# A change to a kernel

A Trainium2 kernel in raw Bass. Each change is traced through the code before it is run; then its result is given, and at the end why.

## The inputs

From the reference program:

~~~python
kernel_name = 'mk_adj_ffn_d4_adj_256_16a8cf'
~~~

The reference program's inputs, by name, type and shape:

~~~text
x: float32 [2708, 256]
adj: float32 [2708, 2708]
L0_gnn_W: float32 [256, 512]
L0_ffn_router_w: float32 [32, 256]
L0_ffn_router_b: float32 [32]
L0_ffn_W1: float32 [32, 256, 64]
L0_ffn_b1: float32 [32, 64]
L0_ffn_W2: float32 [32, 64, 256]
L0_ffn_b2: float32 [32, 256]
L1_gnn_W1: float32 [256, 256]
L1_gnn_b1: float32 [256]
L1_gnn_W2: float32 [256, 256]
L1_gnn_b2: float32 [256]
L1_gnn_W3: float32 [256, 256]
L1_gnn_b3: float32 [256]
L1_gnn_g1: float32 [256]
L1_gnn_be1: float32 [256]
L1_gnn_g2: float32 [256]
L1_gnn_be2: float32 [256]
L1_gnn_g3: float32 [256]
L1_gnn_be3: float32 [256]
L1_ffn_gate_w: float32 [256, 8]
L1_ffn_gate_b: float32 [8]
L1_ffn_W1: float32 [8, 256, 512]
L1_ffn_b1: float32 [8, 512]
L1_ffn_W2: float32 [8, 512, 256]
L1_ffn_b2: float32 [8, 256]
L2_gnn_W_proj: float32 [256, 256]
L2_gnn_b_proj: float32 [256]
L2_gnn_W_gcn: float32 [256, 256]
L2_gnn_b_gcn: float32 [256]
L2_ffn_Wg: float32 [256, 8]
L2_ffn_bg: float32 [8]
L2_ffn_bias: float32 [8]
L2_ffn_W1: float32 [8, 256, 512]
L2_ffn_b1: float32 [8, 512]
L2_ffn_W2: float32 [8, 512, 256]
L2_ffn_b2: float32 [8, 256]
L3_gnn_Wm: float32 [256, 256]
L3_gnn_al: float32 [64]
L3_gnn_ar: float32 [64]
L3_ffn_sW1: float32 [256, 256]
L3_ffn_sb1: float32 [256]
L3_ffn_sW2: float32 [256, 128]
L3_ffn_sb2: float32 [128]
L3_ffn_sW3: float32 [128, 256]
L3_ffn_sb3: float32 [256]
L3_ffn_eW1: float32 [4, 256, 128]
L3_ffn_eb1: float32 [4, 128]
L3_ffn_eW2: float32 [4, 128, 64]
L3_ffn_eb2: float32 [4, 64]
L3_ffn_eW3: float32 [4, 64, 256]
L3_ffn_eb3: float32 [4, 256]
L3_ffn_gW: float32 [256, 4]
L3_ffn_gb: float32 [4]
~~~

## The kernel

This version passes the check below. Parts that the changes do not touch are left out, as marked.

~~~python
from contextlib import ExitStack
import numpy as np
import concourse.bass as bass
from concourse import mybir
F32 = mybir.dt.float32
F16 = mybir.dt.float16
ALU = mybir.AluOpType
ACT = mybir.ActivationFunctionType
AX = mybir.AxisListType
N = 2708
D = 256
P = 128
KT = -(-N // P)
NP = KT * P
FT = D // P
CH = 6
CW = 452
NC = CH * CW
HALF = NC // 2
CPH = CH // 2
LAST = N - (KT - 1) * P
SHORT = 32
BLOCKS = 2 * KT - 1
AT = 11
ORDER = [*range(AT), KT - 1, *range(AT, KT - 1)]
PR = KT // 2
LN_EPS = 1e-5
HEADS, HF = 4, 64
THIRD = 2 * CW
TOPK_ROWS = 700
# ... lines 31 to 49 left out
NCOLS = _at
# ... lines 51 to 61 left out
W3U = 3072
# ... lines 63 to 68 stand in the diff
        def sb(name, shape, dt=F32):
# ... lines 70 to 74 left out
        XX = sb("XX", [P, KT * D])
        R2 = sb("R2", [P, KT * (HS + D) // 2])
        BIG = sb("BIG", [P, 7 * SLOT + 2048])
# ... lines 78 to 81 left out
        XH = XX[:, 0:NP].bitcast(F16).rearrange("p (f n) -> p f n", f=FT)
        XL = XX[:, NP:2 * NP].bitcast(F16).rearrange("p (f n) -> p f n", f=FT)
        HAh = R2[:, 0:KT * HS // 2].bitcast(F16).rearrange("p (k d) -> p k d", d=HS)
        HAl = R2[:, KT * HS // 2:KT * (HS + D) // 2].bitcast(F16).rearrange("p (k d) -> p k d", d=D)
        HBh = XX[:, 0:KT * P].bitcast(F16).rearrange("p (k d) -> p k d", d=D)
        HBl = XX[:, KT * P:KT * D].bitcast(F16).rearrange("p (k d) -> p k d", d=D)
        def wide(t):
            return SHORT if t == KT - 1 else P
        def pflat(u, t, blocks):
            return BIG[:, u * SLOT:(u + 1) * SLOT].bitcast(F16)[:, 0:blocks * wide(t)]
        def pslot(u, t=0):
            return pflat(u, t, 2 * KT).rearrange("p (h k c) -> p h k c", h=2, k=KT)
        def aslot(u, t=0):
            return BIG[:, u * SLOT:u * SLOT + KT * wide(t)].rearrange("p (k c) -> p k c", k=KT)
# ... lines 96 to 113 left out
        cols = sb("cols", [P, NCOLS])
        rowhl = sb("rowhl", [64, NROWS], F16)
        bghl = sb("bghl", [64, D], F16)
# ... lines 117 to 127 left out
        ones16 = sb("ones16", [64, 512], F16)
# ... lines 129 to 134 left out
        which = sb("which", [P, 2 * KT], F16)
# ... lines 136 to 159 left out
        ps = ctx.enter_context(nc.psum_tensor("ps", [P, 8, 512], F32))
        scratch = nc.dram_tensor("adj_split", (KT, P, 2 * KT * P), F16).ap()
        q_dram = nc.dram_tensor("attention_rows", (HEADS, NP), F32).ap()
        adj_top = nc.dram_tensor("adj_top", (NP, NP), F32).ap()
        xrows = nc.dram_tensor("rows_split", (NP, 2 * D), F16).ap()
# ... lines 165 to 170 stand in the diff
        ln_sd = R2[:, 8 * CW:10 * CW].rearrange("p (u n) -> p u n", u=2)
# ... lines 172 to 181 left out
        def work(at, n, dt=F32):
# ... lines 183 to 188 left out
        hl = work(3072, 512, F16).rearrange("p (u t n) -> p u t n", u=2, t=4)
# ... lines 190 to 217 left out
            def end(self, n):
                return self[n], self.base[n] + self.totals[n]
            def wait(self, eng, n, count):
                if count > 0:
                    eng.wait_ge(self[n], self.base[n] + count)
        class Own:
            def __init__(self, name):
                self.sem, self.n = sem(name), 0
            def inc(self, op):
                op.then_inc(self.sem, 1)
                self.n += 1
                return self.n
        dv, ac, po = Own("dve_own"), Own("act_own"), Own("pool_own")
# ... lines 231 to 244 left out
        LC.done = [(LC["ld"], 16 * len(small)), (LC["v"], CONST_DVE)]
# ... lines 246 to 294 left out
            def __init__(self, src, hi, lo, n, width):
                self.src, self.hi, self.lo, self.n, self.width = src, hi, lo, n, width
                self.base, self.other = wblocks[0], others[0] // 4
                wblocks[0] += n
                self.done = [(WS["lo"], wblocks[0])]
# ... lines 300 to 321 left out
            def __init__(self, i, hi, lo, n):
                self.i, self.parts, self.n, self.done = i, (hi, lo), n, []
            def sp(self, sp, sem):
                for c in range(4):
                    at = slice(c * self.n // 4, (c + 1) * self.n // 4)
                    for h in range(2):
                        sp.dma_start(self.parts[h][:, at], later[self.i - 1, h, :, at]).then_inc(sem, 16)
# ... lines 329 to 332 left out
        class LaterWeights:
            N = 4 * E1 * H1 // ST
# ... lines 335 to 339 left out
            def __init__(self):
                self.base = wblocks[0]
                wblocks[0] += self.N
                others[0] += self.N
# ... lines 344 to 350 left out
            def totals(self):
                return dict(**{n: 16 * len(range(u, self.N, 6)) for u, n in enumerate(self.LD)},
                            **{f"w{u}": 4 * self.N for u in range(4)})
# ... lines 354 to 374 left out
        NF = {0: 4 * E0 * H0, 1: 4 * E1 * H1, 2: 4 * E1 * H1}
        W = {0: Weights(io["w0"], WH, WLo, 4, WB)}
        F = {0: Weights(io["f0"], *fsplit(NF[0]), NF[0] // ST, ST)}
# ... lines 378 to 386 left out
        def root_act(act, q, n, s):
            k = ac.inc(act.activation(nrt[:, 5, q:q + n], mvt[:, q:q + n, 1], ACT.Ln, bias=eps[:, 0:1]))
            act.wait_ge(ac.sem, k)
            act.activation(nrt[:, 0, q:q + n], nrt[:, 5, q:q + n], ACT.Exp, scale=-0.5).then_inc(s["le"], 1)
        def root_pool(pool, q, n, s):
            k = po.inc(pool.tensor_scalar(nrt[:, 5, q:q + n], mvt[:, q:q + n, 1], LN_EPS, None, ALU.add))
            pool.wait_ge(po.sem, k)
            pool.tensor_tensor(nrt[:, 0, q:q + n], nrt[:, 5, q:q + n], mhalf[:, 0:n], ALU.pow).then_inc(s["le"], 1)
# ... lines 395 to 445 left out
        def last_rows(v, h, src, scale=None):
# ... lines 447 to 453 left out
            def __init__(self):
                self.st = Stage("seq", tx=PR, xe=PR, ag=PR, le=PR, rs=PR, y=PR, t=PR, xh=PR, xl=PR, mm=PR, xa=PR,
                                hh=PR, hl=PR)
                self.done = [self.st.end("hl")]
# ... lines 458 to 550 left out
        class C0:
# ... lines 552 to 606 left out
            def dve(self, v):
# ... lines 608 to 619 left out
                for i in range(PR + 5):
# ... lines 621 to 634 left out
                    if i < PR:
                        s.wait(v, "ta", i + 1)
                        for a in range(2):
                            k = stats(v, x[:, 2 * i + a, :], 2 * (i % 3) + a)
                    if i < PR:
# ... lines 640 to 651 stand in the diff
                m = LAST if t == KT - 1 else P
                k = dv.inc(v.scalar_tensor_tensor(x[0:m, t, :], yg2[0:m, t % 4, 0, :], sm[0:m, 0, t, :], x[0:m, t, :],
                                                  ALU.mult, ALU.add))
            v.wait_ge(dv.sem, k)
            for t in (2 * i, 2 * i + 1):
                m = LAST if t == KT - 1 else P
                op = v.scalar_tensor_tensor(x[0:m, t, :], yg2[0:m, t % 4, 1, :], sm[0:m, 1, t, :], x[0:m, t, :],
# ... lines 659 to 664 stand in the diff
            h2 = XX[:, 3072:5120].bitcast(F16).rearrange("p (u h m t c) -> p u h m t c", u=2, h=2, m=FT, t=4)
            def __init__(self, experts, before):
                n = 16 * (KT // 4)
                self.st = Stage("seq", d0=n + 16, d1=n + 16, d2=n, d3=n, ta=PR, ag=PR, le=PR, rs=PR, y=PR, t=PR, xh=PR, xl=PR,
                                fm=self.GR, th=self.GR, h2h=self.GR, h2l=self.GR, mm=PR, hh=PR, hl=PR)
                self.experts, self.before = experts, before
# ... lines 671 to 686 stand in the diff
                    n = self.tiles(g)
                    s.wait(pe, "xl", min(2 * g + 2, PR))
                    s.wait(pe, "th", g)
# ... lines 690 to 708 left out
                for i in range(PR + 8):
# ... lines 710 to 712 left out
                    if 0 <= i - 7 < PR:
# ... lines 714 to 719 stand in the diff
                b0 = _COLS["b_proj"]
                for i in range(PR + 9):
                    j = i - 8
                    if 0 <= j < PR:
                        s.wait(act, "mm", j + 1)
                        act.activation(HAh[:, pair(j), 0:D], bank2(6 + j % 2), ACT.Copy).then_inc(s["hh"], 1)
# ... lines 726 to 734 left out
                    if 0 <= j < PR and (j % 2 == 1 or j == PR - 1):
# ... lines 736 to 743 left out
                        s.wait(act, "th", g + 1)
                        s.wait(act, "mm", 2 * g - 2)
                        act.activation(self.h2[:, g % 2, 0, :, 0:n, :], self.th[:, :, 0:n * P].rearrange("p m (t c) -> p m t c", c=P),
                                       ACT.Copy).then_inc(s["h2h"], 1)
                    if 0 <= i - 1 < PR:
# ... lines 749 to 756 stand in the diff
# ... lines 757 to 802 left out
            def sp(self, sp):
                after(sp, self.experts, W[3])
                expert_rows(sp, self.st)
# ... lines 806 to 922 left out
        def fold_parts(pe, s, out, n, count, stop=True):
            s.wait(pe, "qs", count)
            return pe.matmul(out, fold[:, :], parts[:, 0:n], start=True, stop=stop)
        def stack_high(act, s, pr, a):
            act.wait_ge(ac.sem, ac.n)
            act.activation(pr[32:32 + LAST, 0, KT - 1, :], a[0:LAST, KT - 1, :], ACT.Copy).then_inc(s["hi"], 1)
        def stack_low(v, pr, a):
            return v.tensor_tensor(pr[64:64 + LAST, 0, KT - 1, :], a[0:LAST, KT - 1, :], pr[0:LAST, 0, KT - 1, :], ALU.subtract)
        class Rows:
            def __init__(self, E, w, rows):
                self.E, self.w, self.rows = E, w, rows
            @staticmethod
            def totals():
                return dict(pz=1, rs=KT, y=KT, rh=KT, rl=KT, xv=KT, lg=KT, **{f"sr{u}": 16 * len(range(u, KT, 3)) for u in range(3)})
# ... lines 937 to 972 left out
                v.tensor_tensor(row[:, t % 3, D:2 * D], yln[:, t % 4, :], row[:, t % 3, 0:D], ALU.subtract).then_inc(s["rl"], 1)
# ... lines 974 to 980 left out
        def statistics(v, s, t, q):
# ... lines 982 to 990 stand in the diff
                self.st = Stage("seq", **{f"d{4 + u}": 16 * len(range(u, KT, 3)) for u in range(3)},
                                **{f"w{u}": 16 * len(range(u, KT, 4)) for u in range(4)},
                                hi=KT, lo=KT, used=KT, ev=KT, ag=KT, le=KT, t=KT, zp=1, qp=1, qs=1, **Rows.totals())
# ... lines 994 to 999 left out
            def load(self, sp, t):
                s, o = self.st, ORDER[t]
                dst = aslot(4 + t % 3, o)
                cols = min(P, NC - o * P)
# ... lines 1004 to 1078 left out
            def dve(self, v):
# ... lines 1080 to 1098 left out
                for t in range(KT + 1):
# ... lines 1100 to 1102 left out
                    if t >= 1:
                        s.wait(v, "le", t)
                        newton(v, (t - 1) % 4, 1).then_inc(s["rs"], 1)
                    if t >= 2 and t + 2 < KT:
                        split(t + 2)
                    if t >= 1:
# ... lines 1109 to 1146 stand in the diff
            def right_first(self, m):
                return m > 2 and m % KT not in (0, AT - 1) and not self.right_later(m)
            def early(self, pe, j):
# ... lines 1150 to 1159 left out
            def pe(self, pe):
# ... lines 1161 to 1190 left out
                def turn_at(m):
                    if m < 2:
                        return ((2, 12), (3, 6))[m]
                    late, k = {AT - 2: (1, 14), AT - 1: (2, 9), AT: (2, 6), AT + 1: (1, 21)}.get(m % KT, (1, 16))
                    return m + late, k
                def linear_at(m):
                    if m < 2:
                        return ((3, 2), (3, 14))[m]
                    late, k = {AT - 2: (1, 20), AT - 1: (2, 15), AT: (2, 12), AT + 1: (2, 4), KT - 1: (1, 20)}.get(m % KT, (2, 2))
# ... lines 1200 to 1208 stand in the diff
                        short_tile(pe, s, n % 2, pr, h, l, D)
# ... lines 1210 to 1237 left out
            def act(self, act):
# ... lines 1239 to 1258 left out
                for i in range(3):
                    s.wait(act, "gm", i + 1)
# ... lines 1261 to 1274 stand in the diff
                    turned(m)
                    if m % KT in (AT - 2, KT - 1):
                        right(m)
                for t in range(KT + 2):
# ... lines 1279 to 1291 left out
                        rows.away(act, s, t - 2, 2 * KT)
# ... lines 1293 to 1298 stand in the diff
                names = [("g1", "be1"), ("g2", "be2"), ("g3", "be3")]
# ... lines 1300 to 1310 left out
                    v.tensor_tensor(nrow[:, t, :], nrow[:, t, :], etmp[:, m % 2, :], ALU.add).then_inc(s["ev"], 1)
# ... lines 1312 to 1328 left out
                def count(c):
                    v.wait_ge(s["d6"], s.at("d6") + 16 * c + 16)
                    rows32 = BIG[:, 6 * SLOT:7 * SLOT]
                    v.tensor_scalar(rows32, rows32, 0.0, None, ALU.is_gt, ALU.add, accum_out=cnt[:, c:c + 1]).then_inc(s["cb"], 1)
                for m in range(2 * KT):
# ... lines 1334 to 1341 left out
                    s.wait(v, "le", m + 1)
                    v.wait_ge(dv.sem, dv.inc(newton(v, q, 1, last=False)))
                    norm(m, q).then_inc(s["ny"], 1)
                    s.wait(v, "ny", m + 1)
                    s.wait(v, "xh", m + 1)
# ... lines 1347 to 1354 stand in the diff
                    m, q = 2 * KT + t, 4 + t % 4
# ... lines 1356 to 1363 left out
                    if t < KT:
                        s.wait(v, "le", 2 * KT + 2 * t + 1)
                        v.wait_ge(dv.sem, dv.inc(newton(v, q, 1, last=False)))
                        v.wait_ge(dv.sem, dv.inc(norm(m, q)))
                        o = ORDER[t]
                        v.wait_ge(dv.sem, dv.inc(v.tensor_tensor(x[:, o, :], x[:, o, :], nrow[:, o, :], ALU.add)))
                        statistics(v, s, t, t % 4)
                    if t:
# ... lines 1372 to 1384 stand in the diff
                self.freed = [self.st.end("used")]
# ... lines 1386 to 1406 stand in the diff
                        rows.turn(pe, s, t - 3, 0)
                        short_tile(pe, s, t % 2, pr, HAh, HAl, D)
                        rows.logits(pe, s, t - 3)
# ... lines 1410 to 1417 stand in the diff
                            pe.matmul(last, ones16[:, 0:P], bghl[:, :], start=False, stop=True).then_inc(s["used"], 1)
# ... lines 1419 to 1429 left out
            def pool(self, pool):
                s = self.st
                for t in range(KT + 1):
                    if t >= 1:
# ... lines 1434 to 1486 stand in the diff
                        o, c = ORDER[t - 1], D if t - 1 == AT else 0
                        v.scalar_tensor_tensor(x[:, o, :], ps[:, (t - 1) % 2, c:c + D], 0.0, x[:, o, :], ALU.max, ALU.add)\
                         .then_inc(s["ev"], 1)
                        s.wait(v, "ev", t)
                        statistics(v, s, t - 1, (t - 1) % 4)
# ... lines 1492 to 1501 stand in the diff
                        rows.bias_out(v, s)
        class Route:
            def __init__(self, i, E, kind, prod):
# ... lines 1505 to 1531 left out
            def pe(self, pe):
# ... lines 1533 to 1548 left out
                J = self.J
# ... lines 1550 to 1579 left out
                def link(op):
                    v.wait_ge(dv.sem, dv.inc(op))
# ... lines 1582 to 1699 left out
            def __init__(self, prod):
                self.st = Stage("deg", d=1, r=1, ok=1)
                self.done = [self.st.end("ok")]
# ... lines 1703 to 1715 left out
            def __init__(self, prod):
                self.st = Stage("many", mx=1, ar=1, ok=1)
                self.prod = prod
                self.done = [self.st.end("ok")]
# ... lines 1720 to 1751 left out
            def sp(self, sp):
                s = self.st
                for j in range(self.J):
                    s.wait(sp, "yo", j + 1)
                    sp.dma_start(ys_dram[j * P:(j + 1) * P, :], yo[:, j % 4, :]).then_inc(s[f"w{j % 4}"], 16)
# ... lines 1757 to 1853 left out
                    v.tensor_tensor(hl[:, u, 0:1, :], hact[:, u, 0:1, :], hh[:, u, 0:1, :], ALU.subtract).then_inc(s["lo"], 1)
# ... lines 1855 to 1864 left out
        class Experts:
            HT = H1 // P
            def __init__(self, i, b1, func, route):
                self.i, self.J, self.Q = i, TILES[E1], GROUPS[E1]
                J, Q = self.J, self.Q
# ... lines 1870 to 2018 left out
                    v.tensor_tensor(hl2[:, u, :, :], hact2[:, u, :, :], hh2[:, u, :, :], ALU.subtract).then_inc(s["lo"], 1)
# ... lines 2020 to 2035 left out
        class TopRows:
            BITS, STEP, REST = 31, 7, 6 + 24 + 3
            def __init__(self, name, before):
                self.st = Stage("top", ld=0, f=0, th=0, v=0, kp=0, tr=0, cp=0, st=0, go=0, ok=1)
                self.before = before
                self.done = [self.st.end("ok")]
            A, F, S, E, O = (BIG[:, i * NP:(i + 1) * NP] for i in range(5))
            X, Y = X2[:, 0:NP], X2[:, NP:2 * NP]
            def branch(self, eng):
                after(eng, *self.before)
                return eng.If(eng.value_load(many[0:1, 0:1], min_val=0, max_val=1) > 0)
            def sp(self, sp):
                s = self.st
                with self.branch(sp):
                    with sp.Fori(0, KT) as t:
                        sp.dma_start(self.A, io["adj"][dyn(t * P, P), :]).then_inc(s["ld"], 16)
                        sp.wait_ge(s["cp"], t + 1)
                        sp.sem_inc(s["go"], 1)
                        sp.dma_start(adj_top.rearrange("(k p) i -> p k i", p=P)[:, :, dyn(t * P, P)],
# ... lines 2055 to 2060 stand in the diff
                with self.branch(act):
# ... lines 2062 to 2067 stand in the diff
                    with pe.Fori(0, KT) as t:
                        pe.wait_ge(s["kp"], t + 1)
# ... lines 2070 to 2072 left out
                        mm.then_inc(s["tr"], 1)
            def dve(self, v):
                s = self.st
# ... lines 2076 to 2127 stand in the diff
                                q2=0, a0=0, a1=0, mk=0, pp=0, gg=0, used=0, ev=0, den=0, inv=0, out=0, nt=0, pad=0, al=0, sp=0, nm=0)
                self.before = before
                self.done = [(self.st["out"], 3 * 2)]
# ... lines 2131 to 2155 left out
                def link(op):
                    n[0] += 1
                    op.then_inc(self.scored, 1)
                    v.wait_ge(self.scored, n[0])
# ... lines 2160 to 2353 left out
            def dve(self, v):
                s = self.st
                links = [0]
                def link(op):
                    links[0] += 1
                    op.then_inc(s["v"], 1)
                    v.wait_ge(s["v"], links[0])
# ... lines 2361 to 2374 left out
                M = gm[:, 1, :].rearrange("p (o h) -> p o h", o=1).to_broadcast([P, KT, HEADS])
# ... lines 2376 to 2424 left out
            def __init__(self, gat):
                self.ln = Stage("seq", mean=CH, d=CH, sq=CH, var=CH, sd=2 * CH, rs=CH, nt=2 * CH, y=CH, hi=CH, lo=CH, d4=32)
                self.gate = Stage("seq", lg=CH, t=CH, xv=3, cw=3, fm=3, a=12, tr=CH, rh=CH, rl=CH, gb=1, gm=1)
                self.st = Stage("last", bc=CH, hm=9 * CH, ha=9 * CH, hw=2 * CH, hi=9 * CH, lo=9 * CH, yd=CH, ev=CH)
                self.gat = gat
# ... lines 2430 to 2569 left out
                def square(c):
                    u = c % 2
                    n.wait(act, "d", c + 1)
                    act.activation(self.sq_[:, u, :, :], self.d_[:, u, :, :], ACT.Square).then_inc(n["sq"], 1)
# ... lines 2574 to 2655 left out
                def link(op):
                    v.wait_ge(dv.sem, dv.inc(op))
# ... lines 2658 to 2679 left out
                    v.tensor_tensor(XL[:, :, chunk(c)], self.d_[:, c % 2, :, :], XH[:, :, chunk(c)], ALU.subtract).then_inc(n["lo"], 1)
# ... lines 2681 to 2715 left out
                        v.tensor_tensor(cwl[0:E, chunk(c)], ps[0:E, 5 - c % 2, 0:CW], cwh[0:E, chunk(c)], ALU.subtract).then_inc(g["rl"], 1)
# ... lines 2717 to 2739 left out
                        v.tensor_tensor(self.lo[:, i, :], src, self.hi[:, i, :], ALU.subtract).then_inc(s["lo"], 1)
# ... lines 2741 to 2769 left out
        p1 = P1(c0, e0, p0)
# ... lines 2771 to 2777 stand in the diff
# ... lines 2778 to 2782 left out
        def _(sp):
# ... lines 2784 to 2790 left out
            p1.sp(sp)
# ... lines 2792 to 2798 stand in the diff
# ... lines 2799 to 2802 left out
        def _(act):
# ... lines 2804 to 2859 left out
        def _(pe):
# ... lines 2861 to 2865 left out
            p1.pe(pe)
# ... lines 2867 to 2873 stand in the diff
# ... lines 2874 to 2890 left out
    adjT = np.zeros((NP, NC), f32)
# ... lines 2892 to 2900 left out
    for n, E, H in ((0, E0, H0), (1, E1, H1), (2, E1, H1)):
        w1 = i[f"L{n}_ffn_W1"].transpose(1, 0, 2).reshape(D, E * H)
        w2 = i[f"L{n}_ffn_W2"].reshape(E * H, D)
# ... lines 2904 to 2918 left out
        at = slice(e % 2 * H0, (e % 2 + 1) * H0)
# ... lines 2920 to 2946 left out
    io = {k[3:]: nc.dram_tensor(k, v.shape, mybir.dt.from_np(v.dtype), kind="ExternalInput").ap()
          for k, v in arrays.items()}
# ... lines 2949 to 2953 left out
~~~

## The check

Each version is built for the chip and then run in the instruction-level simulator with its race detector on. The run must end, and the outputs must be finite and agree with the reference within bounds. A version can fail by a data race, a semaphore race, a deadlock, NaN or inf, wrong values, a read of memory that it has not written, or a refusal by the build. The simulator fills memory that was never written with NaN and refuses most reads of bytes that still belong to an earlier tile.

## Change 1, to the kernel above

~~~diff
--- before.py
+++ after.py
@@ -63,6 +63,12 @@
 ST = 512
 SLOT = KT * P
 HS = D + 2
+RING = 4
+AHEAD = (0, 1, 2, 3, 5, 7, 9, 13, 15, 18)
+LATE = tuple(t for t in range(KT) if t not in AHEAD)
+SQUARES = tuple(4 * i + 2 for i in range(len(AHEAD)))
+COUNTS = tuple(m for m in range(2 * KT) if m % 6 in (1, 3)) + tuple(range(2 * KT + 2, 3 * KT, 3))
+assert len(COUNTS) == KT, COUNTS
 def build(nc, io):
     ctx = ExitStack()
     with ctx:
@@ -165,6 +171,7 @@
         ys_dram = nc.dram_tensor("expert_out", (2 * NP + P * JMAX, D), F32).ap()
         later = nc.dram_tensor("experts_split", (2, 2, P, 4 * E1 * H1), F16).ap()
         last = nc.dram_tensor("last_split", (2, P, W3U), F16).ap()
+        filtered = nc.dram_tensor("filter_split", (len(AHEAD), P, BLOCKS * P), F16).ap()
         DUMP = 2 * NP
         ln_d = R2[:, 0:4 * CW].rearrange("p (u f n) -> p u f n", u=2, f=FT)
         ln_sq = R2[:, 4 * CW:8 * CW].rearrange("p (u f n) -> p u f n", u=2, f=FT)
@@ -640,12 +647,14 @@
                         aggregates(v, s, i, k)
                     if 0 <= i - 1 < PR:
                         scales(v, s, i - 1)
-        def expert_rows(sp, s):
+        def expert_rows(sp, s, beside={}):
             src = ys_dram[0:2 * NP, :].rearrange("(a t p) n -> p a t n", a=2, p=P)
             for t in range(KT):
                 if t >= 4:
                     s.wait(sp, "ta", (t - 4) // 2 + 1)
                 sp.dma_start(yg2[:, t % 4, :, :], src[:, :, t, :]).then_inc(s[f"d{t % 4}"], 16)
+                if t in beside:
+                    beside[t]()
         def take_two(v, s, i):
             for t in (2 * i, 2 * i + 1):
                 v.wait_ge(s[f"d{t % 4}"], s.at(f"d{t % 4}") + 16 * (t // 4) + 16)
@@ -659,6 +668,7 @@
                                             ALU.mult, ALU.add)
             op.then_inc(s["ta"], 1)
         class C1:
+            BESIDE = PR - 2
             GR = -(-PR // 2)
             xg4 = XX[:, 0:2048].bitcast(F16).rearrange("p (u h f t c) -> p u h f t c", u=2, h=2, f=FT, t=4)
             th = XX[:, 2048:3072].rearrange("p (m n) -> p m n", m=FT)
@@ -671,16 +681,17 @@
                 self.done = [self.st.end("hl")]
             def tiles(self, g):
                 return 4 if 4 * g + 4 <= KT else KT - 4 * g
-            def sp(self, sp):
+            def sp(self, sp, filter):
                 after(sp, self.experts, W[2], *self.before)
-                expert_rows(sp, self.st)
+                expert_rows(sp, self.st, {6: lambda: filter.part_load(sp, 0), 9: lambda: filter.part_load(sp, 1),
+                                          12: lambda: filter.part_load(sp, 2), 15: lambda: filter.part_load(sp, 3)})
             def pool(self, pool):
                 s = self.st
                 after(pool, *self.before)
                 for i in range(PR):
                     s.wait(pool, "ag", i + 1)
                     root_pool(pool, 2 * (i % 3), 2, s)
-            def pe(self, pe):
+            def pe(self, pe, beside):
                 s = self.st
                 after(pe, self.experts, W[2], *self.before)
                 def project(g):
@@ -714,6 +725,8 @@
                         linear(i - 7)
                     if 0 <= i - 1 < PR:
                         turns(pe, s, i - 1, 2 + (i - 1) % 2)
+                    if i >= 10:
+                        beside.early(pe, i - 10)
             def act(self, act, filter):
                 s = self.st
                 after(act, *self.before)
@@ -749,8 +762,6 @@
                         normals(act, s, i - 1)
                     if i == PR + 2:
                         filter.tanh(act, 0)
-                    if i == PR + 5:
-                        filter.first_part(act, 0)
             def dve(self, v, filter):
                 s = self.st
                 after(v, *self.before)
@@ -982,9 +993,9 @@
             k = stats(v, x[:, ORDER[t], :], q)
             v.wait_ge(dv.sem, k)
             aggregate(v, q).then_inc(s["ag"], 1)
-        def zero_tail(pool, s):
-            s.wait(pool, "lo", AT - 2)
-            pool.memset(aslot(4 + AT % 3, KT - 1)[:, :, NC - (KT - 1) * P:SHORT], 0.0).then_inc(s["zp"], 1)
+        def zero_tail(pool, s, j=AT):
+            s.wait(pool, "lo", j - 2)
+            pool.memset(aslot(4 + j % 3, KT - 1)[:, :, NC - (KT - 1) * P:SHORT], 0.0).then_inc(s["zp"], 1)
         class P0:
             def __init__(self, flow):
                 self.rows = Rows(E0, 4 * D, ["router_b"])
@@ -1109,38 +1120,71 @@
                         rows.low(v, s, t - 1)
                     if t == 4:
                         rows.bias_out(v, s)
+        class Kept:
+            def __init__(self, *done):
+                self.done = list(done)
         class P1:
             def __init__(self, flow, free, kept):
                 self.rows = Rows(E1, 6 * D, ["gate_b"])
                 T3 = 3 * KT
-                self.st = Stage("seq", **{f"d{u}": 16 * T3 // 6 for u in range(6)}, d6=16 * KT, cb=KT,
+                F = len(AHEAD)
+                self.st = Stage("seq", **{f"d{u}": 16 * len(range(u, T3, RING)) for u in range(RING)}, d6=16 * KT, cb=KT,
+                                d5=16 * F, r=F, h2h=F, hi=F, lo=F, d4=16 * F,
                                 used=T3, e1=T3, ev=T3, ag=T3 + KT, le=T3 + KT, ny=2 * KT, xh=2 * KT, xl=2 * KT, sq=2 * KT, mm=2 * KT,
                                 hh=2 * KT, hl=2 * KT, t=T3, **LATER.totals(), dg=14, gm=4, gb=4, qp=3, qs=3, **Rows.totals())
                 self.flow, self.free, self.kept = flow, free, kept
                 self.H = [(HAh, HAl), (HBh, HBl), (HAh, HAl)]
                 self.done = [self.st.end(n) for n in ("sr0", "sr1", "sr2", "lg", "w0", "w1", "w2", "w3")]
                 self.ready = [self.st.end(n) for n in ("w0", "w1", "w2", "w3", "lg")]
-                self.freed = [self.st.end(n) for n in ("used", "rl", "cb", "w0", "w1", "w2", "w3")]
+                self.freed = [self.st.end(n) for n in ("used", "rl", "cb", "w0", "w1", "w2", "w3", "d4")]
                 self.counted = [self.st.end("cb")]
+                self.stored = Kept(self.st.end("d4"))
             def sp(self, sp):
                 s = self.st
                 after(sp, self.free, self.kept)
                 for n in range(3 * KT + 3):
-                    if n < 6:
-                        self.flow.st.wait(sp, "ta", (2, 4, 6, 8, 9, 10)[n])
-                    s.wait(sp, "used", n - 5)
-                    g = n - 2 * KT - 5
+                    if n < RING:
+                        self.flow.st.wait(sp, "ta", (2, 4, 6, 8)[n])
+                    s.wait(sp, "used", n - RING + 1)
+                    g = n - 2 * KT - RING + 1
                     if 0 <= g - 3 < LATER.GROUPS:
                         LATER.store(sp, s, g - 3)
                     if n < 3 * KT:
                         o = ORDER[n % KT]
-                        sp.dma_start(pflat(n % 6, o, BLOCKS), scratch[o][:, 0:BLOCKS * wide(o)]).then_inc(s[f"d{n % 6}"], 16)
+                        sp.dma_start(pflat(n % RING, o, BLOCKS), scratch[o][:, 0:BLOCKS * wide(o)]).then_inc(s[f"d{n % RING}"], 16)
                     if 0 <= g < LATER.GROUPS:
                         LATER.load(sp, s, g)
-                    if n == 2 or n % 3 == 2 and n > 5:
-                        c = max(n - 5, 0) // 3
-                        s.wait(sp, "cb", c)
-                        sp.dma_start(BIG[:, 6 * SLOT:7 * SLOT], io["adj"][c * P:(c + 1) * P, :]).then_inc(s["d6"], 16)
+                    for c in range(KT):
+                        if n == (COUNTS[c - 1] + 5 if c else 2):
+                            s.wait(sp, "cb", c)
+                            sp.dma_start(BIG[:, 6 * SLOT:7 * SLOT], io["adj"][c * P:(c + 1) * P, :]).then_inc(s["d6"], 16)
+                    for i in range(len(AHEAD) + 1):
+                        if n == (SQUARES[i - 1] + 7 if i else 3):
+                            s.wait(sp, "lo", i)
+                            if i < len(AHEAD):
+                                self.raw_load(sp, i)
+                            if i:
+                                sp.dma_start(filtered[i - 1], pflat(4, 0, BLOCKS)).then_inc(s["d4"], 16)
+            def raw_load(self, sp, i):
+                o = ORDER[AHEAD[i]]
+                src = io["adjT"].rearrange("(k p) i -> p k i", p=P)[:, :, o * P:(o + 1) * P]
+                sp.dma_start(aslot(5), src).then_inc(self.st["d5"], 16)
+            def filter_square(self, v, i):
+                self.st.wait(v, "d5", 16 * i + 16)
+                v.scalar_tensor_tensor(aslot(5), aslot(5), 0.0, aslot(5), ALU.max, ALU.mult).then_inc(self.st["r"], 1)
+            def filter_tanh(self, act, i):
+                self.st.wait(act, "r", i + 1)
+                act.activation(aslot(5), aslot(5), ACT.Tanh).then_inc(self.st["h2h"], 1)
+            def filter_high(self, act, i):
+                s = self.st
+                s.wait(act, "h2h", i + 1)
+                s.wait(act, "d4", 16 * i)
+                ac.inc(act.activation(pslot(4)[:, 0], aslot(5), ACT.Copy))
+                stack_high(act, s, pslot(4), aslot(5))
+            def filter_low(self, v, i):
+                self.st.wait(v, "hi", i + 1)
+                v.tensor_tensor(pslot(4)[:, 1, 0:KT - 1], aslot(5)[:, 0:KT - 1], pslot(4)[:, 0, 0:KT - 1], ALU.subtract)
+                stack_low(v, pslot(4), aslot(5)).then_inc(self.st["lo"], 1)
             @staticmethod
             def right_later(m):
                 return m in (1, 2) or m % KT in (AT, AT + 1, AT + 2)
@@ -1200,9 +1244,9 @@
                     return m + late, k
                 for n in range(2, T3):
                     p, t = n // KT, n % KT
-                    s.wait(pe, f"d{n % 6}", 16 * (n // 6) + 16)
+                    s.wait(pe, f"d{n % RING}", 16 * (n // RING) + 16)
                     s.wait(pe, "e1", n - 1)
-                    pr, (h, l) = pslot(n % 6, ORDER[t]), self.H[p]
+                    pr, (h, l) = pslot(n % RING, ORDER[t]), self.H[p]
                     if t == AT:
                         if p == 2:
                             rows.turn(pe, s, t - 3, 2 * KT)
@@ -1261,14 +1305,19 @@
                     act.activation(gbe[:, i, :, :].rearrange("p w n -> p (w n)"), ps[:, 5 + i, :], ACT.Copy).then_inc(s["gb"], 1)
                 s.wait(act, "gm", 4)
                 act.activation(bghl[0:1, :], ps[0:1, 4, 0:D], ACT.Copy).then_inc(s["gb"], 1)
+                act.preload_act_table_set("exp_and_others")
                 for m in range(2 * KT):
                     raw(m)
                     if self.right_first(m):
                         right(m - 1)
-                    s.wait(act, "ag", m + 1)
-                    root_act(act, m % 4, 1, s)
                     if m % KT == AT - 1:
                         parts_out(act, s, (m + 1) % 2, D, m // KT + 1)
+                    if m - 1 in SQUARES:
+                        self.filter_tanh(act, SQUARES.index(m - 1))
+                    if m - 2 in SQUARES:
+                        self.filter_high(act, SQUARES.index(m - 2))
+                    if m == 2 * KT - 1:
+                        act.preload_act_table_set("natural_log_exp_and_others")
                     high(m)
                     if self.right_later(m):
                         right(m - 1)
@@ -1293,6 +1342,9 @@
                     if 0 <= t - 2 < LATER.GROUPS:
                         LATER.high(act, s, t - 2)
             def pool(self, pool):
+                for m in range(2 * KT):
+                    self.st.wait(pool, "ag", m + 1)
+                    root_pool(pool, m % 4, 1, self.st)
                 LATER.low(pool)
             def dve(self, v):
                 s, rows = self.st, self.rows
@@ -1347,8 +1399,12 @@
                     v.tensor_tensor(row[:, m % 3, D:2 * D], nrow[:, t, :], row[:, m % 3, 0:D], ALU.subtract).then_inc(s["xl"], 1)
                     if self.right_later(m):
                         right(m - 1)
-                    if m % 3 == 1:
-                        count(m // 3)
+                    if m in COUNTS:
+                        count(COUNTS.index(m))
+                    if m in SQUARES:
+                        self.filter_square(v, SQUARES.index(m))
+                    if m - 2 in SQUARES:
+                        self.filter_low(v, SQUARES.index(m - 2))
                     if m % KT in (AT - 2, KT - 1):
                         right(m)
                 for t in range(KT + 1):
@@ -1372,13 +1428,15 @@
                         rows.low(v, s, t - 1)
                     if t == 5:
                         rows.bias_out(v, s)
-                    if t < KT and m % 3 == 1:
-                        count(m // 3)
+                    if t < KT and m in COUNTS:
+                        count(COUNTS.index(m))
         class P2:
             def __init__(self, flow, free, top):
                 self.rows = Rows(E1, 4 * D, ["bg", "bias"])
-                self.st = Stage("seq", **{f"d{4 + u}": 16 * len(range(u, KT, 3)) for u in range(3)}, r=KT, nn=KT, zp=1,
-                                hi=KT, lo=KT, used=KT, ev=KT, ag=KT, le=KT, t=KT, qp=1, qs=1, **Rows.totals())
+                L = len(LATE)
+                self.st = Stage("seq", **{f"d{4 + u}": 16 * len(range(u, L, 3)) for u in range(3)},
+                                **{f"d{u}": 16 * len([t for t in AHEAD if t % 4 == u]) for u in range(4)},
+                                r=L, nn=L, zp=1, hi=L, lo=L, used=KT, ev=KT, ag=KT, le=KT, t=KT, qp=1, qs=1, **Rows.totals())
                 self.flow, self.free, self.top = flow, free, top
                 self.done = [self.st.end(n) for n in ("sr0", "sr1", "sr2", "lg")]
                 self.ready = [self.st.end("lg")]
@@ -1386,21 +1444,51 @@
             def sp(self, sp):
                 s = self.st
                 after(sp, self.free, self.top)
+                def raw(src, j):
+                    s.wait(sp, "lo", j - 2)
+                    o = ORDER[LATE[j]]
+                    cols = min(P, NC - o * P)
+                    sp.dma_start(aslot(4 + j % 3, o)[:, :, 0:cols], src[:, :, o * P:o * P + cols]).then_inc(s[f"d{4 + j % 3}"], 16)
                 def loads(src):
                     src = src.rearrange("(k p) i -> p k i", p=P)
-                    for t in range(KT):
-                        s.wait(sp, "lo", t - 2)
-                        o = ORDER[t]
-                        cols = min(P, NC - o * P)
-                        sp.dma_start(aslot(4 + t % 3, o)[:, :, 0:cols], src[:, :, o * P:o * P + cols]).then_inc(s[f"d{4 + t % 3}"], 16)
+                    free = [(t - 3, 0, t) for t in AHEAD if t >= 4]
+                    free += [(LATE[j - 3] - 1 if j >= 3 else -3, 1, j) for j in range(len(LATE))]
+                    for _, late, i in sorted(free):
+                        if late:
+                            raw(src, i)
+                        else:
+                            self.part_load(sp, i)
                 with sp.If(sp.value_load(many[0:1, 0:1], min_val=0, max_val=1) > 0):
                     loads(adj_top)
                 with sp.Else():
                     loads(io["adjT"])
+            def part_load(self, sp, t):
+                s = self.st
+                s.wait(sp, "used", t - 3)
+                sp.dma_start(pflat(t % 4, 0, BLOCKS), filtered[AHEAD.index(t)]).then_inc(s[f"d{t % 4}"], 16)
+            def split_ready(self, pe, t):
+                if t in AHEAD:
+                    n = len([a for a in AHEAD if a % 4 == t % 4 and a <= t])
+                    self.st.wait(pe, f"d{t % 4}", 16 * n)
+                else:
+                    self.st.wait(pe, "lo", LATE.index(t) + 1)
+            def early(self, pe, j):
+                s = self.st
+                if j == 0:
+                    for t in range(2):
+                        self.split_ready(pe, t)
+                self.flow.st.wait(pe, "hl", j + 1)
+                for t in range(2):
+                    for k in (2 * j, 2 * j + 1):
+                        three(pe, ps[:, t, :], pslot(t), k, HAh, HAl, D, k == 0, False)
+                    if j == PR - 1:
+                        pe.matmul(ps[:, t, 0:D], ones16[:, 0:P], bghl[:, :], start=False, stop=True).then_inc(s["used"], 1)
             def pe(self, pe):
                 s, rows = self.st, self.rows
-                for t in range(KT):
-                    s.wait(pe, "lo", t + 1)
+                for j in range(self.flow.BESIDE, PR):
+                    self.early(pe, j)
+                for t in range(2, KT):
+                    self.split_ready(pe, t)
                     s.wait(pe, "ev", t - 1)
                     pr = pslot(t % 4, ORDER[t])
                     if t == AT:
@@ -1410,8 +1498,6 @@
                         continue
                     out = ps[:, t % 2, :]
                     for k in range(KT):
-                        if t == 0 and k % 2 == 0:
-                            self.flow.st.wait(pe, "hl", k // 2 + 1)
                         if t == AT + 1 and k == 10:
                             last = ps[:, AT % 2, D:2 * D]
                             fold_parts(pe, s, last, D, 1, stop=False)
@@ -1434,53 +1520,46 @@
                         s.wait(pool, "ag", t)
                         root_pool(pool, (t - 1) % 4, 1, s)
                     if t == AT - 4:
-                        zero_tail(pool, s)
-            def tanh(self, act, t):
-                a = aslot(4 + t % 3, ORDER[t])
-                self.st.wait(act, "r", t + 1)
+                        zero_tail(pool, s, LATE.index(AT))
+            def tanh(self, act, j):
+                a = aslot(4 + j % 3, ORDER[LATE[j]])
+                self.st.wait(act, "r", j + 1)
                 act.activation(a, a, ACT.Tanh).then_inc(self.st["nn"], 1)
-            def first_part(self, act, t):
-                s = self.st
-                s.wait(act, "nn", t + 1)
+            def first_part(self, act, j):
+                s, t = self.st, LATE[j]
+                s.wait(act, "nn", j + 1)
                 s.wait(act, "used", t - 3)
-                pr, a = pslot(t % 4, ORDER[t]), aslot(4 + t % 3, ORDER[t])
+                pr, a = pslot(t % 4, ORDER[t]), aslot(4 + j % 3, ORDER[t])
                 ac.inc(act.activation(pr[:, 0], a, ACT.Copy))
                 stack_high(act, s, pr, a)
             def act(self, act):
                 s, rows = self.st, self.rows
-                for t in (1, 2):
-                    self.tanh(act, t)
-                    self.first_part(act, t)
                 for t in range(KT + 3):
                     if 0 <= t - 3 < KT:
                         rows.away(act, s, t - 3, 0)
-                    if t + 3 < KT:
-                        self.tanh(act, t + 3)
+                    if t + 3 in LATE[1:]:
+                        self.tanh(act, LATE.index(t + 3))
                     if t == AT:
                         parts_out(act, s, t % 2, D, 1)
-                    if t + 3 < KT:
-                        self.first_part(act, t + 3)
+                    if t + 3 in LATE:
+                        self.first_part(act, LATE.index(t + 3))
                     if 0 <= t - 2 < KT:
                         rows.high(act, s, t - 2, 0)
                 act.preload_act_table_set("natural_log_exp_and_others")
-            def square(self, v, t):
-                s, a = self.st, aslot(4 + t % 3, ORDER[t])
-                s.wait(v, f"d{4 + t % 3}", 16 * (t // 3) + 16)
-                if t == AT:
+            def square(self, v, j):
+                s, a = self.st, aslot(4 + j % 3, ORDER[LATE[j]])
+                s.wait(v, f"d{4 + j % 3}", 16 * (j // 3) + 16)
+                if LATE[j] == AT:
                     s.wait(v, "zp", 1)
                 v.scalar_tensor_tensor(a, a, 0.0, a, ALU.max, ALU.mult).then_inc(s["r"], 1)
             def dve(self, v):
                 s, rows = self.st, self.rows
-                def split(t):
-                    s.wait(v, "hi", t + 1)
-                    pr, a = pslot(t % 4, ORDER[t]), aslot(4 + t % 3, ORDER[t])
+                def split(j):
+                    t = LATE[j]
+                    s.wait(v, "hi", j + 1)
+                    pr, a = pslot(t % 4, ORDER[t]), aslot(4 + j % 3, ORDER[t])
                     v.tensor_tensor(pr[:, 1, 0:KT - 1], a[:, 0:KT - 1], pr[:, 0, 0:KT - 1], ALU.subtract)
                     stack_low(v, pr, a).then_inc(s["lo"], 1)
-                split(0)
-                self.square(v, 1)
-                self.square(v, 2)
-                split(1)
-                self.square(v, 3)
                 for t in range(KT + 2):
                     if 1 <= t <= KT:
                         s.wait(v, "used", t)
@@ -1492,10 +1571,10 @@
                     if t >= 2:
                         s.wait(v, "le", t - 1)
                         newton(v, (t - 2) % 4, 1).then_inc(s["rs"], 1)
-                    if t + 2 < KT:
-                        split(t + 2)
-                    if t + 4 < KT:
-                        self.square(v, t + 4)
+                    if t + 2 in LATE:
+                        split(LATE.index(t + 2))
+                    if t + 4 in LATE[1:]:
+                        self.square(v, LATE.index(t + 4))
                     if t >= 2:
                         rows.low(v, s, t - 2)
                     if t == 4:
@@ -2055,6 +2134,12 @@
                                      self.O.rearrange("p (k i) -> p k i", k=KT)).then_inc(s["st"], 16)
                         sp.wait_ge(s["st"], 16 * t + 16)
                         sp.sem_inc(s["go"], 1)
+                    src = adj_top.rearrange("(k p) i -> p k i", p=P)
+                    for i, t in enumerate(AHEAD):
+                        sp.dma_start(aslot(0), src[:, :, ORDER[t] * P:(ORDER[t] + 1) * P]).then_inc(s["ld"], 16)
+                        sp.wait_ge(s["cp"], KT + i + 1)
+                        sp.dma_start(filtered[i], pflat(1, 0, BLOCKS)).then_inc(s["st"], 16)
+                        sp.wait_ge(s["st"], 16 * KT + 16 * i + 16)
                 sp.sem_inc(s["ok"], 1)
             def act(self, act):
                 s = self.st
@@ -2062,6 +2147,14 @@
                     with act.Fori(0, KT) as t:
                         act.wait_ge(s["f"], t + 1)
                         act.activation(self.F, self.F, ACT.Tanh).then_inc(s["th"], 1)
+                    for i in range(len(AHEAD)):
+                        pr, a = pslot(1), aslot(0)
+                        act.wait_ge(s["f"], KT + i + 1)
+                        act.activation(a, a, ACT.Tanh).then_inc(s["th"], 1)
+                        act.wait_ge(s["th"], KT + i + 1)
+                        act.activation(pr[:, 0], a, ACT.Copy).then_inc(s["tr"], 1)
+                        act.wait_ge(s["tr"], KT + i + 1)
+                        act.activation(pr[32:32 + LAST, 0, KT - 1, :], a[0:LAST, KT - 1, :], ACT.Copy).then_inc(s["kp"], 1)
             def pe(self, pe):
                 s = self.st
                 with self.branch(pe):
@@ -2076,52 +2169,60 @@
                 A, F, S, E, O = self.A, self.F, self.S, self.E, self.O
                 cand, bit, trial, ge = (bits[:, i, :] for i in range(4))
                 left, n = room[:, 0, :], room[:, 1, :]
-                with self.branch(v), v.Fori(0, KT) as t:
-                    at = t * (self.BITS * self.STEP + self.REST)
-                    done = 0
-                    def link(op, more=0):
-                        nonlocal done
-                        op.then_inc(s["v"], 1)
-                        done += 1
-                        v.wait_ge(s["v"], at + more + done)
-                    v.wait_ge(s["ld"], 16 * t + 16)
-                    v.scalar_tensor_tensor(F, A, 0.0, A, ALU.max, ALU.mult).then_inc(s["f"], 1)
-                    link(v.memset(cand, 0))
-                    link(v.memset(bit, 1 << self.BITS - 1))
-                    v.wait_ge(s["th"], t + 1)
-                    v.sem_inc(s["go"], 1)
-                    with v.Fori(0, self.BITS) as b:
-                        more = b * self.STEP
-                        link(v.tensor_tensor(trial, cand, bit, ALU.bitwise_or), more)
-                        link(v.tensor_scalar(S, F, trial.bitcast(F32), None, ALU.is_ge), more)
-                        link(v.tensor_reduce(n, S, AX.X, ALU.add), more)
-                        link(v.tensor_scalar(ge, n, float(TOPK_ROWS), None, ALU.is_ge), more)
-                        link(v.tensor_tensor(ge, ge, bit, ALU.mult), more)
-                        link(v.tensor_tensor(cand, cand, ge, ALU.bitwise_or), more)
-                        link(v.tensor_scalar(bit, bit, 1, None, ALU.logical_shift_right), more)
+                with self.branch(v):
+                    with v.Fori(0, KT) as t:
+                        at = t * (self.BITS * self.STEP + self.REST)
+                        done = 0
+                        def link(op, more=0):
+                            nonlocal done
+                            op.then_inc(s["v"], 1)
+                            done += 1
+                            v.wait_ge(s["v"], at + more + done)
+                        v.wait_ge(s["ld"], 16 * t + 16)
+                        v.scalar_tensor_tensor(F, A, 0.0, A, ALU.max, ALU.mult).then_inc(s["f"], 1)
+                        link(v.memset(cand, 0))
+                        link(v.memset(bit, 1 << self.BITS - 1))
+                        v.wait_ge(s["th"], t + 1)
                         v.sem_inc(s["go"], 1)
-                    at = at + (self.BITS - 1) * self.STEP
-                    value = cand.bitcast(F32)
-                    link(v.tensor_scalar(S, F, value, None, ALU.is_gt))
-                    link(v.tensor_reduce(n, S, AX.X, ALU.add))
-                    link(v.tensor_scalar(left, n, -1.0, float(TOPK_ROWS), ALU.mult, ALU.add))
-                    link(v.tensor_scalar(E, F, value, None, ALU.is_equal))
-                    src, a, b, step = E, self.X, self.Y, 1
-                    while step < NP:
-                        link(v.tensor_copy(a[:, 0:step], src[:, 0:step]))
-                        link(v.tensor_tensor(a[:, step:NP], src[:, step:NP], src[:, 0:NP - step], ALU.add))
-                        src, a, b = a, b, a
-                        step *= 2
-                    link(v.scalar_tensor_tensor(src, src, left, E, ALU.is_le, ALU.mult))
-                    link(v.tensor_tensor(src, src, S, ALU.add))
-                    link(v.tensor_tensor(A, A, src, ALU.mult))
-                    v.sem_inc(s["kp"], 1)
-                    assert done == self.STEP + self.REST, done
-                    v.wait_ge(s["tr"], t + 1)
-                    for k in range(0, KT, 4):
-                        w = min(4, KT - k) * P
-                        op = v.tensor_copy(O[:, k * P:k * P + w], ps[:, k // 4, 0:w])
-                    op.then_inc(s["cp"], 1)
+                        with v.Fori(0, self.BITS) as b:
+                            more = b * self.STEP
+                            link(v.tensor_tensor(trial, cand, bit, ALU.bitwise_or), more)
+                            link(v.tensor_scalar(S, F, trial.bitcast(F32), None, ALU.is_ge), more)
+                            link(v.tensor_reduce(n, S, AX.X, ALU.add), more)
+                            link(v.tensor_scalar(ge, n, float(TOPK_ROWS), None, ALU.is_ge), more)
+                            link(v.tensor_tensor(ge, ge, bit, ALU.mult), more)
+                            link(v.tensor_tensor(cand, cand, ge, ALU.bitwise_or), more)
+                            link(v.tensor_scalar(bit, bit, 1, None, ALU.logical_shift_right), more)
+                            v.sem_inc(s["go"], 1)
+                        at = at + (self.BITS - 1) * self.STEP
+                        value = cand.bitcast(F32)
+                        link(v.tensor_scalar(S, F, value, None, ALU.is_gt))
+                        link(v.tensor_reduce(n, S, AX.X, ALU.add))
+                        link(v.tensor_scalar(left, n, -1.0, float(TOPK_ROWS), ALU.mult, ALU.add))
+                        link(v.tensor_scalar(E, F, value, None, ALU.is_equal))
+                        src, a, b, step = E, self.X, self.Y, 1
+                        while step < NP:
+                            link(v.tensor_copy(a[:, 0:step], src[:, 0:step]))
+                            link(v.tensor_tensor(a[:, step:NP], src[:, step:NP], src[:, 0:NP - step], ALU.add))
+                            src, a, b = a, b, a
+                            step *= 2
+                        link(v.scalar_tensor_tensor(src, src, left, E, ALU.is_le, ALU.mult))
+                        link(v.tensor_tensor(src, src, S, ALU.add))
+                        link(v.tensor_tensor(A, A, src, ALU.mult))
+                        v.sem_inc(s["kp"], 1)
+                        assert done == self.STEP + self.REST, done
+                        v.wait_ge(s["tr"], t + 1)
+                        for k in range(0, KT, 4):
+                            w = min(4, KT - k) * P
+                            op = v.tensor_copy(O[:, k * P:k * P + w], ps[:, k // 4, 0:w])
+                        op.then_inc(s["cp"], 1)
+                    for i in range(len(AHEAD)):
+                        pr, a = pslot(1), aslot(0)
+                        v.wait_ge(s["ld"], 16 * KT + 16 * i + 16)
+                        v.scalar_tensor_tensor(a, a, 0.0, a, ALU.max, ALU.mult).then_inc(s["f"], 1)
+                        v.wait_ge(s["kp"], KT + i + 1)
+                        v.tensor_tensor(pr[:, 1, 0:KT - 1], a[:, 0:KT - 1], pr[:, 0, 0:KT - 1], ALU.subtract)
+                        stack_low(v, pr, a).then_inc(s["cp"], 1)
         class GAT:
             def __init__(self, name, before):
                 self.st = Stage("gat", v=0, mx=0, ar=0, e=0, ex=0, tr=0, qt=0, qs=0, qm=0, q0=0, q1=0,
@@ -2771,7 +2872,7 @@
         many_rows = Many(p1)
         r1 = Route(1, E1, "softmax", p1)
         e1 = Experts(1, _COLS["L1_b1"], ACT.Gelu, r1)
-        top = TopRows("top", [e1, many_rows])
+        top = TopRows("top", [e1, many_rows, p1.stored])
         c1 = C1(e1, [top])
         p2 = P2(c1, e1, top)
         r2 = Route(2, E1, "top2", p2)
@@ -2792,7 +2893,7 @@
             r1.sp(sp)
             e1.sp(sp)
             top.sp(sp)
-            c1.sp(sp)
+            c1.sp(sp, p2)
             p2.sp(sp)
             r2.sp(sp)
             gat.early_sp(sp, r2)
@@ -2867,7 +2968,7 @@
             r1.pe(pe)
             e1.pe(pe)
             top.pe(pe)
-            c1.pe(pe)
+            c1.pe(pe, p2)
             p2.pe(pe)
             r2.pe(pe)
             e2.pe(pe)
~~~

### Trace

1. The diff, hunk by hunk.
 - Constants: `RING`, `AHEAD` (10 tiles), `LATE`, `SQUARES`, `COUNTS` with an assert.
 - DRAM `filtered`.
 - `expert_rows`: a `beside` callback after the load of tile t.
 - C1: `sp` calls `filter.part_load` for 0..3 after t = 6, 9, 12, 15; `pe` calls `beside.early` (banks 0, 1); `first_part` leaves `act`.
 - `zero_tail`: index j.
 - P1: ring of 4 slots (`d0..d3`), slot 4 for the split, slot 5 for raw, slot 6 for counts; semaphores `d5`, `r`, `h2h`, `hi`, `lo`, `d4`; roots for m below 2 * KT move to `pool`.
 - P2: ring of raw tiles indexed by `LATE`; `d0..d3` for `part_load`; `split_ready`; `early`.
 - TopRows: an extra loop that recomputes `filtered`; the calls pass `p2` and `p1.stored`.

2. Constants. KT = 22, PR = 11, AT = 11, LAST = 20, BLOCKS = 43. `COUNTS`: m%6 in (1, 3) below 44 gives 1, 3, 7, 9, ..., 37, 39, 43, which is 15; 46..64 by 3 gives 7; the sum is 22 and the assert holds. `LATE` = 4, 6, 8, 10, 11, 12, 14, 16, 17, 19, 20, 21, 12 entries. `SQUARES` = 2, 6, ..., 38. `AHEAD` omits position AT, so no tile of it is the short one; the highest column is ORDER[18] = 17, ending at 2304, inside NC = 2712.

3. P1's new chain, by hand. i = 0: at n = 3 sp issues `raw_load(0)` into slot 5 (`d5` 16); DVE at m = 2 waits 16 and increments `r`; ACT at m = 3 waits `r` 1 and runs Tanh (`h2h` 1); at m = 4 it copies into slot 4 and stacks the last rows (`hi` 1); DVE at m = 4 subtracts (`lo` 1). At n = 9 sp waits `lo` 1, loads raw 1 and stores `filtered[0]` (`d4` 16). i = 1: ACT at m = 8 waits `d4` 16 before slot 4 is overwritten. Can that close a cycle? The store at n = 9 needs `used` 6, which is tile 5, before ACT's block at m = 8. Last: store at n = 45, `lo` 10, `used` 42; the DVE work sits at m = 40. No cycle appears.

4. Stack order: does the subtract see both ACT writes? `stack_high` first does `act.wait_ge(ac.sem, ac.n)`, and `filter_low` waits `hi`. The full copy is therefore complete before the partial writes, and both before the read.

5. Counts: the load at n = COUNTS[c-1] + 5 follows `cb` c, needing `used` only up to two tiles beyond the count's own m. Slot 6 is not overwritten early.

6. Roots on Pool: `root_pool` uses `nrt`, `mvt` and `mhalf`, SBUF operands already used in C1 by Pool, so GpSimd meets no PSUM. P1's `ag` and `le` counts stay one per m for m below 2 * KT.

7. TopRows: the added trips count on from KT: `ld` 16*KT + 16i + 16, `f`, `th`, `kp`, `cp` at KT+i+1. ACT's `tr` increments follow PE's KT ones, since `f` KT+1 comes from DVE after its wait on `tr` KT. `st` is waited before the next trip rewrites slot 1. Ordering against P1's stores: `branch` performs `after(eng, *self.before)`, which now includes `p1.stored`. C1's sp waits for `top` before any `part_load`, so `filtered` is complete when read.

8. `early` on PE: C1 calls j = i - 10 for i = 10..18, so j = 0..8; P2 calls 9, 10. It waits `hl` j+1. Up to i = 17 `linear(i-7)` issued j + 3 in the same trip, and at i = 18 all are issued, so the producer was issued already. Banks 0 and 1 stay open over C1; C1's visible banks are 2, 3, 6, 7. The banks of `project` are in omitted lines; nothing is concluded about them.

9. `part_load` in C1: which semaphore does it raise? `self.st` is P2's stage, and `.then_inc(s[f"d{t % 4}"], 16)` gives d0, d1, d2, d3. C1's own row loads raise `then_inc(s[f"d{t % 4}"], 16)` of C1's stage. Both stages are `Stage("seq", ...)`. Are these the same hardware counters? The constructor is left out, but `return self[n], self.base[n] + self.totals[n]` and `wait` adding `self.base[n]` have sense only if a later stage of a group continues on the same semaphore from where earlier totals end. The old P2 named its loads `d4..d6`, disjoint from C1's `d0..d3`, while its tanh 0 already ran inside C1. The printed lines therefore point to sharing.

10. With sharing, run d0, relative to C1's base; C1's total is n + 16 = 96, so P2's base would be 96. C1's increments: t = 0, 4, 8, 12, 16, 20. `part_load(0)` is issued after t = 6, between t = 4 and t = 8. `take_two` waits `s.at(...) + 16 * (t // 4) + 16`: t = 4 needs 32, t = 8 needs 48.
 At t = 6, sp has waited only `ta` 2, which covers tiles 0 to 3; tile 4's load may be in flight beside `part_load(0)`. A value of 32 can be tile 0 plus sixteen increments drawn from either transfer. The value 48 is reached by t = 0, t = 4 and `part_load(0)` alone, with tile 8 not landed.

11. Is there a line that separates them? `part_load` has `s.wait(sp, "used", t - 3)`, which is nonpositive for t = 0..3, and `wait` skips it. So no line does. P2's base of 96 protects only P2's reader (112 needs all increments); it does nothing for C1's readers. The Trainium skill warns of exactly this: two DMAs in flight on one semaphore let the later one fill the earlier one's count, since the engines post their increments independently. The same occurs on d1 (after t = 9: tile 13's wait of 64), d2 (after t = 12) and d3 (after t = 15).

12. Remaining: `part_load` for t ≥ 5 comes after C1's loads have been issued, with `used` t-3 ≥ 2, which follows C1's `hl`; it is sound. `split_ready` counts per residue: t = 5 is the second on d1, 32; t = 13 the fourth (1, 5, 9, 13), 64; consistent with the totals. `first_part` for t = 4 waits `used` 1 before overwriting slot 0. P2's ring on `lo` j-2 is in order.

13. Weighing. Arithmetic, loop order and the stored filter tiles hold. The fault that stands is step 10: C1's waits on d0..d3 can be met by `part_load` increments of P2. It is present on every schedule as an ambiguity, and is met in C1, before any stale `yg2` row could show as a data race or wrong value. The doubt is that the stage constructor is unseen; if it gave each stage its own counters the change would appear sound. The forecast is a semaphore race.

Verdict before the run: it fails with a semaphore race (chance of passing: 24 in 100).

### Result

The version failed with a semaphore race.

~~~text
SemaphoreRace: DVE (I-12994) waits for semaphore $177 seq_d0 >= 464, which can be met by SP (I-925) (incremented it to 464) and also by SP (I-930) (incremented it to 480): on hardware the wait may pass after either.
~~~

## Trying a fix

Steps 9 to 11 found it. $177 seq_d0 is shared: DVE's wait for 464 fits C1's tile 4, 32 above a base of 432. SP's I-925, the tile 4 load, reaches 464; I-930, part_load(0), reaches 480. P2's part loads need other semaphores on all four residues.

~~~diff
--- before.py
+++ after.py
@@ -1436,5 +1436,5 @@
                 L = len(LATE)
                 self.st = Stage("seq", **{f"d{4 + u}": 16 * len(range(u, L, 3)) for u in range(3)},
-                                **{f"d{u}": 16 * len([t for t in AHEAD if t % 4 == u]) for u in range(4)},
+                                **{f"w{u}": 16 * len([t for t in AHEAD if t % 4 == u]) for u in range(4)},
                                 r=L, nn=L, zp=1, hi=L, lo=L, used=KT, ev=KT, ag=KT, le=KT, t=KT, qp=1, qs=1, **Rows.totals())
                 self.flow, self.free, self.top = flow, free, top
@@ -1466,9 +1466,9 @@
                 s = self.st
                 s.wait(sp, "used", t - 3)
-                sp.dma_start(pflat(t % 4, 0, BLOCKS), filtered[AHEAD.index(t)]).then_inc(s[f"d{t % 4}"], 16)
+                sp.dma_start(pflat(t % 4, 0, BLOCKS), filtered[AHEAD.index(t)]).then_inc(s[f"w{t % 4}"], 16)
             def split_ready(self, pe, t):
                 if t in AHEAD:
                     n = len([a for a in AHEAD if a % 4 == t % 4 and a <= t])
-                    self.st.wait(pe, f"d{t % 4}", 16 * n)
+                    self.st.wait(pe, f"w{t % 4}", 16 * n)
                 else:
                     self.st.wait(pe, "lo", LATE.index(t) + 1)
~~~

C1's row loads become the only increments in flight on d0 to d3. P2's totals, increments and waits all move to w0 to w3, which C1 does not name and P1 already uses, so no further semaphore is needed. Each reuse of a w semaphore follows PE's use of the earlier tile. The risk is a left-out stage or late wait on the w semaphores, or a fault in the C1 overlap that the first message hid. A pass is more likely than not. Chance of passing: 72 in 100.

The patched version passed the check.

The run confirms that P2's early loads can count on `w0` to `w3` and that this cures the fault; the patched version was not run on a chip. It adds no wait and gives up none of the change's overlap. The base of 432 in the first try rests on left-out stage totals. The run does not prove the three renamed lines singly.

## Why change 1 failed

A wait for a count names one DMA only if no other increment can stand in for it. Before the change SP issued P2's loads after all of C1's; the last of C1's could still be in flight then, but P2's loads counted on `d4` to `d6`, which C1 does not use.

A chip would be harmed too (not run): the Trainium skill's DMA page says that two DMAs in flight on one semaphore let a wait pass before the first has fully landed, so DVE could read stale `yg2` rows.

The trace in hindsight. The forecast before the first run was right, and steps 9 to 11 decided it. Of step 10's two cases, 32 is the likely reading of the message, and 48 is the same fault one wait later on that semaphore. Step 5's "up to two tiles beyond" is a loose bound: at n = COUNTS + 5 the wait is for a count of COUNTS + 2, whose last tile is COUNTS + 1, one beyond; its conclusion stands. Step 9 rested on the left-out constructor; the name `seq_d0`, with the patched version that only renames P2's counters, settles it. Step 8 left the banks of `project` open; no data race there was reported.

To carry over. When a load of a later stage is moved into an earlier one, check whether its completion semaphore is one the earlier stage still counts on; two DMAs in flight need separate semaphores if a wait must name one of them.
